# First full version of the fused S4D convolution, residual and top-2 LoRA FFN kernel, hand-synchronised over five engines

A Trainium2 kernel in raw Bass, reviewed for correctness before it was run.

## The reference

~~~python
import numpy as np
import jax
import jax.numpy as jnp
def _softmax(x, axis=-1):
    return jax.nn.softmax(x, axis=axis)
def _gelu(x):
    return jax.nn.gelu(x, approximate=True)
def _silu(x):
    return jax.nn.silu(x)
def _sigmoid(x):
    return jax.nn.sigmoid(x)
def _layernorm(x, axis=-1, eps=1e-05):
    m = jnp.mean(x, axis=axis, keepdims=True)
    v = jnp.var(x, axis=axis, keepdims=True)
    return (x - m) / jnp.sqrt(v + eps)
def _scatter_add(tgt, idx, src, axis=0):
    return tgt.at[idx].add(src)
def _segment_sum(src, seg, n):
    return jax.ops.segment_sum(src, seg, n)
kernel_name = 'mk_adaln_ffn_d1_seqx_r4_d19bf0'
def setup_inputs(seed: int=0):
    np.random.seed(seed)
    _w = jnp.asarray
    def _rec_inputs():
        import jax
        import jax.numpy as jnp
        _rk = jax.random.key(seed)
        x = -0.0003929 + 0.9999 * jax.random.normal(jax.random.fold_in(_rk, 1), (128, 64, 1024), jnp.float32)
        _lenS = 64 - jax.random.randint(jax.random.fold_in(_rk, 7), (128,), 0, max(1, 64 // 4) + 1, jnp.int32)
        _lenS2 = 64 - jax.random.randint(jax.random.fold_in(_rk, 8), (128,), 0, max(1, 64 // 4) + 1, jnp.int32)
        itok_B_8_3872 = jax.random.randint(jax.random.fold_in(_rk, 11), (128,), 8, 3873, jnp.int32)
        return (x, itok_B_8_3872)
    x, itok_B_8_3872 = _rec_inputs()
    def _L0_cond_setup():
        import math
        import jax, jax.numpy as jnp
        import numpy as np
        H, N, B, L = (64, 64, 16, 1024)
        DT_MIN, DT_MAX = (0.001, 0.1)
        def _get_kernel(log_dt, C, log_A_real, A_imag, length):
            Cc = C[..., 0] + 1j * C[..., 1]
            dt = jnp.exp(log_dt)
            A = -jnp.exp(log_A_real) + 1j * A_imag
            dtA = A * dt[:, None]
            P = dtA[:, :, None] * jnp.arange(length, dtype=jnp.float32)
            Cs = Cc * (jnp.exp(dtA) - 1.0) / A
            K = 2.0 * jnp.einsum('hn,hnl->hl', Cs, jnp.exp(P)).real
            return K
        key = jax.random.key(seed)
        ks = jax.random.split(key, 6)
        u = jax.random.normal(ks[0], (B, H, L), dtype=jnp.float32)
        length = jax.random.randint(ks[1], (B,), 0, L)
        log_dt = jax.random.uniform(ks[2], (H,), dtype=jnp.float32) * (math.log(DT_MAX) - math.log(DT_MIN)) + math.log(DT_MIN)
        C = jax.random.normal(ks[3], (H, N, 2), dtype=jnp.float32)
        log_A_real = jnp.log(0.5 * jnp.ones((H, N), dtype=jnp.float32))
        A_imag = math.pi * jnp.broadcast_to(jnp.arange(N, dtype=jnp.float32), (H, N))
        D = jax.random.normal(ks[4], (H,), dtype=jnp.float32)
        return {'u': u, 'length': length, 'log_dt': log_dt, 'C': C, 'log_A_real': log_A_real, 'A_imag': A_imag, 'D': D}
    _L0_cond_all = _L0_cond_setup()
    _L0_cond_in = {k: v for k, v in _L0_cond_all.items() if k in ('log_dt', 'C', 'log_A_real', 'A_imag', 'D')}
    del _L0_cond_all
    def _L0_ffn_setup():
        import jax, jax.numpy as jnp
        import numpy as np
        NUM_EXPERTS = 8
        TOP_K = 2
        RANK = 16
        LORA_ALPHA = 32
        SCALING = LORA_ALPHA / RANK
        key = jax.random.key(seed)
        ks = jax.random.split(key, 6)
        B, S, D_IN, D_OUT = (4, 512, 1024, 1024)
        x = jax.random.normal(ks[0], (B, S, D_IN), dtype=jnp.float32)
        W_base = jax.random.normal(ks[1], (D_OUT, D_IN), dtype=jnp.float32) * 0.02
        b_base = jax.random.normal(ks[2], (D_OUT,), dtype=jnp.float32) * 0.02
        W_router = jax.random.normal(ks[3], (NUM_EXPERTS, D_IN), dtype=jnp.float32) * 0.02
        A = jax.random.normal(ks[4], (NUM_EXPERTS, RANK, D_IN), dtype=jnp.float32) * 0.02
        Bm = jax.random.normal(ks[5], (D_OUT, RANK), dtype=jnp.float32) * 0.02
        Bm = jnp.broadcast_to(Bm, (NUM_EXPERTS, D_OUT, RANK)) * jnp.arange(1, NUM_EXPERTS + 1, dtype=jnp.float32)[:, None, None] * 0.2
        return {'x': x, 'W_base': W_base, 'b_base': b_base, 'W_router': W_router, 'A': A, 'B': Bm}
    _L0_ffn_all = _L0_ffn_setup()
    _L0_ffn_in = {k: v for k, v in _L0_ffn_all.items() if k in ('W_base', 'b_base', 'W_router', 'A', 'B')}
    del _L0_ffn_all
    return {'x': x, 'itok_B_8_3872': itok_B_8_3872, 'L0_cond_log_dt': _L0_cond_in['log_dt'], 'L0_cond_C': _L0_cond_in['C'], 'L0_cond_log_A_real': _L0_cond_in['log_A_real'], 'L0_cond_A_imag': _L0_cond_in['A_imag'], 'L0_cond_D': _L0_cond_in['D'], 'L0_ffn_W_base': _L0_ffn_in['W_base'], 'L0_ffn_b_base': _L0_ffn_in['b_base'], 'L0_ffn_W_router': _L0_ffn_in['W_router'], 'L0_ffn_A': _L0_ffn_in['A'], 'L0_ffn_B': _L0_ffn_in['B']}
def reference(x, itok_B_8_3872, L0_cond_log_dt, L0_cond_C, L0_cond_log_A_real, L0_cond_A_imag, L0_cond_D, L0_ffn_W_base, L0_ffn_b_base, L0_ffn_W_router, L0_ffn_A, L0_ffn_B):
    import jax
    import jax.numpy as jnp
    def _L0_cond_ref(u, length, log_dt, C, log_A_real, A_imag, D):
        import math
        import jax, jax.numpy as jnp
        import numpy as np
        H, N, B, L = (64, 64, 16, 1024)
        DT_MIN, DT_MAX = (0.001, 0.1)
        def _get_kernel(log_dt, C, log_A_real, A_imag, length):
            Cc = C[..., 0] + 1j * C[..., 1]
            dt = jnp.exp(log_dt)
            A = -jnp.exp(log_A_real) + 1j * A_imag
            dtA = A * dt[:, None]
            P = dtA[:, :, None] * jnp.arange(length, dtype=jnp.float32)
            Cs = Cc * (jnp.exp(dtA) - 1.0) / A
            K = 2.0 * jnp.einsum('hn,hnl->hl', Cs, jnp.exp(P)).real
            return K
        Bq, Hq, Lq = u.shape
        mask = (jnp.arange(Lq) < length[:, None]).astype(u.dtype)
        u_m = u * mask[:, None, :]
        kernel = _get_kernel(log_dt, C, log_A_real, A_imag, Lq)
        n = 2 * Lq
        k_f = jnp.fft.rfft(kernel, n=n)
        u_f = jnp.fft.rfft(u_m, n=n)
        y = jnp.fft.irfft(u_f * k_f, n=n)[..., :Lq]
        y = y + u_m * D[:, None]
        return y * mask[:, None, :]
    def _L0_ffn_ref(x, W_base, b_base, W_router, A, B):
        import jax, jax.numpy as jnp
        import numpy as np
        NUM_EXPERTS = 8
        TOP_K = 2
        RANK = 16
        LORA_ALPHA = 32
        SCALING = LORA_ALPHA / RANK
        bs, seq, d_in = x.shape
        T = bs * seq
        xf = x.reshape(T, d_in)
        base = xf @ W_base.T + b_base
        logits = xf @ W_router.T
        rw, sel = jax.lax.top_k(logits, TOP_K)
        rw = jax.nn.softmax(rw, axis=-1)
        onehot = jax.nn.one_hot(sel, NUM_EXPERTS, dtype=rw.dtype)
        w = jnp.einsum('tk,tke->te', rw, onehot)
        h = jnp.einsum('td,erd->ter', xf, A)
        lora = jnp.einsum('ter,te,eor->to', h, w, B) * SCALING
        return (base + lora).reshape(bs, seq, -1)
    x = x + _L0_ffn_ref(_L0_cond_ref(x, itok_B_8_3872, L0_cond_log_dt, L0_cond_C, L0_cond_log_A_real, L0_cond_A_imag, L0_cond_D), L0_ffn_W_base, L0_ffn_b_base, L0_ffn_W_router, L0_ffn_A, L0_ffn_B)
    return x
_drawn_inputs = setup_inputs
def setup_inputs(seed=0):
    import zlib
    import numpy as np
    out = dict(_drawn_inputs(seed))
    spreads = {'L0_cond_log_A_real': (-0.6931471824645996, 0.2)}
    factors = {'L0_ffn_b_base': 4.058}
    for name, (base, spread) in spreads.items():
        noise = np.random.default_rng([zlib.crc32(name.encode()), seed]).standard_normal(out[name].shape)
        drawn = base * np.exp(spread * noise) if base else spread * noise
        out[name] = jnp.asarray(drawn.astype(out[name].dtype))
    for name, factor in factors.items():
        out[name] = (out[name] * factor).astype(out[name].dtype)
    return out
~~~

## The kernel

A first version; none has passed the check yet.

The kernel builds the S4D convolution kernel on chip from two small sine and decay tables, stores it zero-padded in DRAM, and reads it back per head as Toeplitz blocks. Each head's masked input is transposed, convolved on TensorE, masked again, and passed through one matmul that gives base output, LoRA-A output and router logits. Top-2 routing runs on VectorE, and the LoRA-B product accumulates into the same PSUM banks before the residual and bias are added. Matmul operands are split into float32r high and low parts so that three products approach fp32 accuracy, and the head loop is software-pipelined with semaphores.

~~~python
from contextlib import ExitStack
import math
import numpy as np
import concourse.bass as bass
from concourse import mybir
F32 = mybir.dt.float32
F32R = mybir.dt.float32r
I32 = mybir.dt.int32
AX_X = mybir.AxisListType.X
ALU = mybir.AluOpType
ACT = mybir.ActivationFunctionType
P = 128
BANK = 512
MAGIC = 1.5 * 2.0 ** 23
LOG2E = 1.0 / math.log(2.0)
LN2_HI = 0.693359375
LN2_LO = math.log(2.0) - LN2_HI
TWO_PI_1 = 6.28125
TWO_PI_2 = math.floor((2 * math.pi - TWO_PI_1) * 2.0 ** 20) / 2.0 ** 20
TWO_PI_3 = 2 * math.pi - TWO_PI_1 - TWO_PI_2
PI_BELOW = 3.1415925
def s4d_lora_ffn(nc, x, lengths, log_dt, C, log_A_real, A_imag, D, W_base, b_base, W_router, A_lora, B_lora, out):
    B, H, L = x.shape
    N = A_imag.shape[1]
    E, R, _ = A_lora.shape
    O = W_base.shape[0]
    ER = E * R
    NC = L // P
    HALF = NC // 2
    HC = HALF * P
    assert B == P and ER == P and 2 * N == P and HC == BANK and O == L and H % 4 == 0
    SCALING = 32.0 / R
    COLS = O + ER + E
    SEG = [0, 388, 776, COLS]
    LSEG = [0, 388, 776, O]
    A0, R0 = O - SEG[2], O + ER - SEG[2]
    PW = 32
    NA = L // PW
    HP = H // 2
    Q4 = P // NA
    H8 = HP // Q4
    PAD = P
    ROW = PAD + L
    XS = 4
    TS = 2
    UNROLL = 4
    ROUTE_STEPS = 10
    k_dram = nc.dram_tensor("k_split_dram", [H, 2, ROW], F32, kind="Internal")
    with ExitStack() as ctx:
        def sb(name, shape, dt):
            return ctx.enter_context(nc.sbuf_tensor(name, shape, dt))
        def sem(name):
            return ctx.enter_context(nc.semaphore(name))
        w_hi = sb("w_hi", [P, NC, COLS], F32R)
        w_lo = sb("w_lo", [P, NC, COLS], F32R)
        b2_hi = sb("b2_hi", [P, O], F32R)
        b2_lo = sb("b2_lo", [P, O], F32R)
        bias_rows = sb("bias_rows", [P, O], F32)
        mask_rows = sb("mask_rows", [P, L], F32)
        mask_cols = sb("mask_cols", [P, NC, P], F32)
        ident = sb("ident", [P, P], F32)
        lower = sb("lower", [P, E, E], F32)
        rank_limit = sb("rank_limit", [P, E], F32)
        half_pi = sb("half_pi", [P, 1], F32)
        x_slot = sb("x_slot", [P, XS, L], F32)
        xm = sb("xm", [P, L], F32)
        u_hi = sb("u_hi", [P, NC, P], F32R)
        u_lo = sb("u_lo", [P, NC, P], F32R)
        ym = sb("ym", [P, NC, P], F32)
        y_hi = sb("y_hi", [P, NC, P], F32R)
        y_lo = sb("y_lo", [P, NC, P], F32R)
        toep = sb("toep", [P, TS, 2, L], F32R)
        logit = sb("logit", [P, E], F32)
        top = sb("top", [P, 1], F32)
        below = sb("below", [P, E], F32)
        weight = sb("weight", [P, E], F32)
        before = sb("before", [P, E, E], F32)
        balance = sb("balance", [P, E, E], F32)
        rank = sb("rank", [P, E], F32)
        gate = sb("gate", [P, E], F32)
        total = sb("total", [P, 1], F32)
        hw = sb("hw", [P, E, R], F32)
        hwt_hi = sb("hwt_hi", [P, P], F32R)
        hwt_lo = sb("hwt_lo", [P, P], F32R)
        w_stage = sb("w_stage", [P, 2, L], F32)
        theta = sb("theta", [P, HP, 2 * PW], F32)
        turns = sb("turns", [P, HP, 2 * PW], F32)
        magn = sb("magn", [P, HP, 2 * PW], F32)
        tab_re = sb("tab_re", [P, HP, 2 * PW], F32)
        tab_im = sb("tab_im", [P, HP, 2 * PW], F32)
        pos = sb("pos", [P, 2, PW], F32)
        coef = sb("coef", [P, 4, HP], F32)
        nat4 = sb("nat4", [N, 4, 2, N], F32)
        lin = sb("lin", [H, N + 1], F32)
        aim = sb("aim", [H, N], F32)
        cc = sb("cc", [H, N, 2], F32)
        small = [sb(f"small{i}", [H, N + 1], F32) for i in range(10)]
        ki = sb("ki", [H, N + 1], I32)
        len_col = sb("len_col", [P, 1], I32)
        len_colf = sb("len_colf", [P, 1], F32)
        len_row = sb("len_row", [P, P], I32)
        len_rowf = sb("len_rowf", [P, P], F32)
        chunk_pos = sb("chunk_pos", [P, NC], F32)
        d_tile = sb("d_tile", [P, H], F32)
        xm_reversed = bass.AP(xm, P - 1, [[L, P], [P, NC], [-1, P]])
        kf = ym[:, 0:HALF, :].rearrange("p c n -> p (c n)").rearrange("p (a h n) -> p a h n", a=2, h=H8)
        zeros = y_hi[0:H, 0:2, :]
        k_split = y_lo[:].rearrange("p c n -> p (c n)").rearrange("p (s a h n) -> p s a h n", s=2, a=2, h=H8)
        ps_base = [ctx.enter_context(nc.psum_tensor(f"ps_base{s}", [P, BANK], F32)) for s in range(3)]
        ps_y = [ctx.enter_context(nc.psum_tensor(f"ps_y{s}", [P, BANK], F32)) for s in range(2)]
        ps_u = [ctx.enter_context(nc.psum_tensor(f"ps_u{s}", [P, BANK], F32)) for s in range(2)]
        ps_h = ctx.enter_context(nc.psum_tensor("ps_h", [P, BANK], F32))
        params_in = sem("params_in")
        lens_in = sem("lens_in")
        bias_in = sem("bias_in")
        d_in = sem("d_in")
        stage_in = [sem(f"stage_in{i}") for i in range(4)]
        router_in = sem("router_in")
        const_ready = sem("const_ready")
        zeros_ready = sem("zeros_ready")
        lens_float = sem("lens_float")
        masks_ready = sem("masks_ready")
        pool_chain = sem("pool_chain")
        dve_chain = sem("dve_chain")
        half_angle = sem("half_angle")
        half_sin = sem("half_sin")
        nat_ready = sem("nat_ready")
        nat_turned = sem("nat_turned")
        coef_ready = sem("coef_ready")
        decay_arg = sem("decay_arg")
        decay_ready = sem("decay_ready")
        angle_ready = sem("angle_ready")
        sincos_ready = sem("sincos_ready")
        tables_ready = sem("tables_ready")
        k_done = sem("k_done")
        k_ready = sem("k_ready")
        k_stored = sem("k_stored")
        wt_turned = sem("wt_turned")
        wt_hi_ready = sem("wt_hi_ready")
        wt_lo_ready = sem("wt_lo_ready")
        x_loaded = [sem(f"x_loaded{i}") for i in range(XS)]
        toep_loaded = [sem(f"toep_loaded{i}") for i in range(TS)]
        stored = [sem(f"stored{i}") for i in range(XS)]
        x_masked = sem("x_masked")
        x_biased = sem("x_biased")
        u_turned = sem("u_turned")
        u_hi_ready = sem("u_hi_ready")
        u_lo_ready = sem("u_lo_ready")
        conv_done = sem("conv_done")
        y_masked = sem("y_masked")
        y_hi_ready = sem("y_hi_ready")
        y_lo_ready = sem("y_lo_ready")
        base_done = sem("base_done")
        route_chain = sem("route_chain")
        below_ready = sem("below_ready")
        weight_ready = sem("weight_ready")
        hw_ready = sem("hw_ready")
        hw_turned = sem("hw_turned")
        hwt_hi_ready = sem("hwt_hi_ready")
        hwt_lo_ready = sem("hwt_lo_ready")
        lora_done = sem("lora_done")
        out_ready = [sem(f"out_ready{s}") for s in range(3)]
        NB = O // P
        stage = [w_stage[:, 0, :], w_stage[:, 1, :], x_slot[:, 2, :], x_slot[:, 3, :]]
        router_stage = xm[0:E, :]
        blocks = [(W_base[P * i:P * (i + 1), :], P * i) for i in range(NB)]
        blocks.append((A_lora.rearrange("e r d -> (e r) d"), O))
        units = [(stage[i % 4], col, c0, P) for i, (_, col) in enumerate(blocks) for c0 in (0, HALF)]
        B_UNIT = len(units)
        NUNITS = B_UNIT + 3
        b_slot = len(blocks) % 4
        unit_bank = [ps_y[0], ps_y[1], ps_u[0], ps_u[1]]
        EARLY = 4
        def weight_unit(eng, u):
            if u >= 4:
                eng.wait_ge(wt_hi_ready, u - 3)
                eng.wait_ge(wt_lo_ready, u - 3)
            bank = unit_bank[u % 4]
            if u < B_UNIT:
                src, _, c0, _ = units[u]
                blk = u // 2
                eng.wait_ge(stage_in[blk % 4], 16 * (blk // 4 + 1))
                for k in range(HALF):
                    mm = eng.transpose(bank[:, k * P:(k + 1) * P], src[:, (c0 + k) * P:(c0 + k + 1) * P], ident[:])
            elif u < B_UNIT + 2:
                half = u - B_UNIT
                eng.wait_ge(stage_in[b_slot], 16 * (len(blocks) // 4) + 16 * E)
                for k in range(HALF):
                    c = half * HALF + k
                    mm = eng.transpose(bank[:, k * P:(k + 1) * P], stage[b_slot][:, c * P:(c + 1) * P], ident[:])
            else:
                eng.wait_ge(router_in, 16)
                for c in range(NC):
                    mm = eng.transpose(bank[:, c * E:(c + 1) * E], router_stage[:, c * P:(c + 1) * P],
                                       ident[0:E, 0:E])
            mm.then_inc(wt_turned, 1)
        def unit_views(u):
            bank = unit_bank[u % 4]
            if u < B_UNIT:
                _, col, c0, n = units[u]
                src = bank[:].rearrange("p (c n) -> p c n", c=HALF)
                return src, w_hi[:, c0:c0 + HALF, col:col + n], w_lo[:, c0:c0 + HALF, col:col + n], 1.0
            if u < B_UNIT + 2:
                at = (u - B_UNIT) * HC
                return bank[:], b2_hi[:, at:at + HC], b2_lo[:, at:at + HC], SCALING
            src = bank[:, 0:NC * E].rearrange("p (c n) -> p c n", c=NC)
            return src, w_hi[:, :, O + ER:COLS], w_lo[:, :, O + ER:COLS], 1.0
        def weight_hi(eng, u):
            eng.wait_ge(wt_turned, u + 1)
            src, hi, _, factor = unit_views(u)
            eng.activation(hi, src, ACT.Copy, scale=factor).then_inc(wt_hi_ready, 1)
        def weight_lo(eng, u):
            eng.wait_ge(wt_hi_ready, u + 1)
            src, hi, lo, factor = unit_views(u)
            eng.scalar_tensor_tensor(out=lo, in0=src, scalar=factor, in1=hi.bitcast(F32),
                                     op0=ALU.mult, op1=ALU.subtract).then_inc(wt_lo_ready, 1)
        def toeplitz_source(h):
            return bass.AP(k_dram, h * (2 * ROW) + PAD - (P - 1), [[1, P], [ROW, 2], [1, L]])
        block = ctx.enter_context(nc.Block())
        @block.sync
        def _(sp):
            sp.dma_start(lin[:, 0:N], log_A_real).then_inc(params_in, 16)
            sp.dma_start(lin[:, N:N + 1], log_dt.rearrange("(h o) -> h o", o=1)).then_inc(params_in, 16)
            sp.dma_start(aim[:], A_imag).then_inc(params_in, 16)
            sp.dma_start(cc[:], C).then_inc(params_in, 16)
            sp.dma_start(len_col[:], lengths.rearrange("(b o) -> b o", o=1)).then_inc(lens_in, 16)
            sp.dma_start(len_row[:], bass.AP(lengths.tensor, 0, [[0, P], [1, B]])).then_inc(lens_in, 16)
            for i in range(2):
                sp.dma_start(stage[i], blocks[i][0]).then_inc(stage_in[i], 16)
            for h in range(2):
                sp.dma_start(x_slot[:, h, :], x[:, h, :]).then_inc(x_loaded[h], 16)
            for i in range(2, 4):
                sp.dma_start(stage[i], blocks[i][0]).then_inc(stage_in[i], 16)
            sp.dma_start(router_stage, W_router).then_inc(router_in, 16)
            sp.dma_start(bias_rows[:], bass.AP(b_base.tensor, 0, [[0, P], [1, O]])).then_inc(bias_in, 16)
            for q in range(Q4):
                sp.dma_start(d_tile[NA * q:NA * q + 1, :], D.rearrange("(o h) -> o h", o=1)).then_inc(d_in, 16)
            sp.wait_ge(zeros_ready, 1)
            sp.dma_start(bass.AP(k_dram, 0, [[2 * ROW, H], [ROW, 2], [1, PAD]]), zeros.bitcast(F32)).then_inc(k_stored, 16)
            for i in range(4, 4 + EARLY // 2):
                sp.wait_ge(wt_turned, 2 * (i - 4) + 2)
                sp.dma_start(stage[i % 4], blocks[i][0]).then_inc(stage_in[i % 4], 16)
            sp.wait_ge(k_ready, 2)
            for q in range(Q4):
                for part in range(2):
                    for par in range(2):
                        dst = bass.AP(k_dram, (2 * q + par) * 2 * ROW + part * ROW + PAD,
                                      [[PW, NA], [2 * Q4 * 2 * ROW, H8], [1, PW]])
                        sp.dma_start(dst, k_split[NA * q:NA * (q + 1), part, par, :, :].bitcast(F32)).then_inc(k_stored, 16)
            sp.wait_ge(k_stored, 16 * (4 * Q4 + 1))
            for h in range(TS):
                sp.dma_start(toep[:, h, :, :].bitcast(F32), toeplitz_source(h)).then_inc(toep_loaded[h], 16)
            for i in range(4 + EARLY // 2, len(blocks)):
                sp.wait_ge(wt_turned, 2 * (i - 4) + 2)
                sp.dma_start(stage[i % 4], blocks[i][0]).then_inc(stage_in[i % 4], 16)
            i = len(blocks)
            sp.wait_ge(wt_turned, 2 * (i - 4) + 2)
            for e in range(E):
                dst = stage[b_slot].rearrange("p (c e r) -> p c e r", c=NB, e=E)[:, :, e, :]
                sp.dma_start(dst, B_lora[e].rearrange("(c p) r -> p c r", p=P)).then_inc(stage_in[b_slot], 16)
            sp.wait_ge(wt_turned, B_UNIT + 2)
            for h in range(2, XS):
                sp.dma_start(x_slot[:, h, :], x[:, h, :]).then_inc(x_loaded[h], 16)
            with sp.Fori(0, H // UNROLL - 1) as t:
                for j in range(UNROLL):
                    i = UNROLL * t + j
                    sp.wait_ge(conv_done, 2 * i + 2)
                    sp.dma_start(toep[:, j % TS, :, :].bitcast(F32), toeplitz_source(i + TS)).then_inc(toep_loaded[j % TS], 16)
                    for s in range(3):
                        sp.wait_ge(out_ready[s], i + 1)
                    sp.dma_start(out[:, i, :], x_slot[:, j, :]).then_inc(stored[j], 16)
                    sp.wait_ge(stored[j], 16 * t + 16)
                    sp.dma_start(x_slot[:, j, :], x[:, i + XS, :]).then_inc(x_loaded[j], 16)
            for j in range(UNROLL):
                i = H - UNROLL + j
                if i + TS < H:
                    sp.wait_ge(conv_done, 2 * i + 2)
                    sp.dma_start(toep[:, j % TS, :, :].bitcast(F32), toeplitz_source(i + TS)).then_inc(toep_loaded[j % TS], 16)
                for s in range(3):
                    sp.wait_ge(out_ready[s], i + 1)
                sp.dma_start(out[:, i, :], x_slot[:, j, :]).then_inc(stored[j], 16)
            for j in range(XS):
                sp.wait_ge(stored[j], 16 * (H // XS))
        @block.gpsimd
        def _(pool):
            count = [0]
            def link(ins):
                count[0] += 1
                ins.then_inc(pool_chain, 1)
                pool.wait_ge(pool_chain, count[0])
            pool.memset(zeros.bitcast(F32), 0.0).then_inc(zeros_ready, 1)
            link(pool.memset(ident[:], 0.0))
            pool.affine_select(out=ident[:], in_=ident[:], compare_op=ALU.not_equal, fill=1.0, base=0,
                               pattern=[[-1, P]], channel_multiplier=1).then_inc(const_ready, 1)
            pool.memset(half_pi[:], math.pi / 2).then_inc(const_ready, 1)
            pool.iota(pos[:, 0, :], [[1, PW]], base=0, channel_multiplier=0,
                      allow_small_or_imprecise_dtypes=True).then_inc(const_ready, 1)
            pool.iota(pos[:, 1, :], [[PW, NA]], base=0, channel_multiplier=0,
                      allow_small_or_imprecise_dtypes=True).then_inc(const_ready, 1)
            pool.iota(chunk_pos[:], [[P, NC]], base=0, channel_multiplier=1,
                      allow_small_or_imprecise_dtypes=True).then_inc(const_ready, 1)
            pool.iota(rank_limit[:], [[1, E]], base=3 - E, channel_multiplier=0,
                      allow_small_or_imprecise_dtypes=True).then_inc(const_ready, 1)
            link(pool.memset(lower[:], 1.0))
            pool.affine_select(out=lower[:], in_=lower[:], compare_op=ALU.is_gt, fill=0.0, base=0,
                               pattern=[[1, E], [-1, E]], channel_multiplier=0).then_inc(const_ready, 1)
            link(pool.iota(mask_rows[:], [[1, L]], base=0, channel_multiplier=0,
                           allow_small_or_imprecise_dtypes=True))
            pool.wait_ge(lens_float, 2)
            link(pool.tensor_scalar(mask_rows[:], mask_rows[:], len_colf[:, 0:1], None, ALU.is_lt))
            for c in range(NC):
                ins = pool.tensor_scalar(mask_cols[:, c, :], len_rowf[:], chunk_pos[:, c:c + 1], None, ALU.is_gt)
                ins.then_inc(masks_ready, 1)
            pool.wait_ge(coef_ready, 2)
            pool.tensor_tensor(
                magn[:],
                coef[:, 0, :].unsqueeze(2).broadcast_to([P, HP, 2 * PW]),
                pos[:].rearrange("p k n -> p (k n)").unsqueeze(1).broadcast_to([P, HP, 2 * PW]),
                ALU.mult).then_inc(decay_arg, 1)
            def mask_x(i, j, loads):
                pool.wait_ge(x_loaded[j], loads)
                pool.tensor_tensor(xm_reversed, x_slot[:, j, :].rearrange("p (c n) -> p c n", c=NC),
                                   mask_rows[:].rearrange("p (c n) -> p c n", c=NC),
                                   ALU.mult).then_inc(x_masked, 1)
                pool.wait_ge(x_masked, i + 1)
                pool.tensor_tensor(x_slot[:, j, :], x_slot[:, j, :], bias_rows[:], ALU.add).then_inc(x_biased, 1)
            pool.wait_ge(wt_turned, NUNITS)
            pool.wait_ge(bias_in, 16)
            mask_x(0, 0, 16)
            for h in (1, 2):
                pool.wait_ge(u_turned, 2 * h)
                mask_x(h, h, 16)
            with pool.Fori(0, H // UNROLL - 1) as t:
                for j in range(UNROLL):
                    i = UNROLL * t + j
                    k = (j + 3) % XS
                    pool.wait_ge(u_turned, 2 * i + 6)
                    mask_x(i + 3, k, 16 * t + 16 + 16 * ((j + 3) // XS))
            i = H - UNROLL
            pool.wait_ge(u_turned, 2 * i + 6)
            mask_x(i + 3, (i + 3) % XS, 16 * (H // XS))
        @block.scalar
        def _(act):
            for u in range(EARLY):
                weight_hi(act, u)
            act.wait_ge(const_ready, 2)
            act.wait_ge(half_angle, 1)
            act.activation(small[4][:, 0:N], small[2][:, 0:N], ACT.Sin, scale=0.5).then_inc(half_sin, 1)
            act.activation(small[5][:, 0:N], small[3][:, 0:N], ACT.Sin, scale=-0.5,
                           bias=half_pi[0:H, :]).then_inc(half_sin, 1)
            act.wait_ge(decay_arg, 1)
            act.activation(magn[:], magn[:], ACT.Exp).then_inc(decay_ready, 1)
            act.wait_ge(angle_ready, 1)
            act.activation(tab_im[:], theta[:], ACT.Sin).then_inc(sincos_ready, 1)
            act.wait_ge(angle_ready, 2)
            act.activation(tab_re[:], turns[:], ACT.Sin, scale=-1.0, bias=half_pi[:]).then_inc(sincos_ready, 1)
            for u in range(EARLY, NUNITS):
                weight_hi(act, u)
            def split_u(i):
                for half in range(2):
                    act.wait_ge(u_turned, 2 * i + half + 1)
                    c = slice(half * HALF, (half + 1) * HALF)
                    act.activation(u_hi[:, c, :], ps_u[half][:].rearrange("p (c n) -> p c n", c=HALF),
                                   ACT.Copy).then_inc(u_hi_ready, 1)
            def split_y(i, half):
                act.wait_ge(y_masked, 2 * i + half + 1)
                c = slice(half * HALF, (half + 1) * HALF)
                act.activation(y_hi[:, c, :], ym[:, c, :], ACT.Copy).then_inc(y_hi_ready, 1)
            def weights(i):
                act.wait_ge(below_ready, i + 1)
                act.activation(weight[:], below[:], ACT.Exp).then_inc(weight_ready, 1)
            def split_hw(i):
                act.wait_ge(hw_turned, i + 1)
                act.activation(hwt_hi[:], ps_h[:, 0:P], ACT.Copy).then_inc(hwt_hi_ready, 1)
            split_u(0)
            split_y(0, 0)
            split_y(0, 1)
            split_u(1)
            def head(i, ahead1=True, ahead2=True):
                weights(i)
                if ahead1:
                    split_y(i + 1, 0)
                split_hw(i)
                if ahead1:
                    split_y(i + 1, 1)
                if ahead2:
                    act.wait_ge(conv_done, 2 * i + 4)
                    split_u(i + 2)
            with act.Fori(0, H // UNROLL - 1) as t:
                for j in range(UNROLL):
                    head(UNROLL * t + j)
            for i in range(H - UNROLL, H):
                head(i, i + 1 < H, i + 2 < H)
        @block.vector
        def _(dve):
            count = [0]
            def link(ins):
                count[0] += 1
                ins.then_inc(dve_chain, 1)
                dve.wait_ge(dve_chain, count[0])
            def ts(o, i, s1, s2, op0, op1):
                link(dve.tensor_scalar(o, i, s1, s2, op0, op1))
            def tt(o, a, b, op):
                link(dve.tensor_tensor(o, a, b, op))
            def stt(o, a, s, b, op0, op1):
                link(dve.scalar_tensor_tensor(out=o, in0=a, scalar=s, in1=b, op0=op0, op1=op1))
            def exponential(v, n, e_out, em1_out, k, r, p):
                ts(r, v, -87.0, 88.0, ALU.max, ALU.min)
                ts(k, r, LOG2E, MAGIC, ALU.mult, ALU.add)
                ts(k, k, -MAGIC, None, ALU.add, ALU.bypass)
                stt(r, k, -LN2_HI, r, ALU.mult, ALU.add)
                stt(r, k, -LN2_LO, r, ALU.mult, ALU.add)
                ts(p, r, 1.0 / 5040, None, ALU.mult, ALU.bypass)
                for f in (720, 120, 24, 6, 2, 1):
                    stt(p, p, 1.0 / f, r, ALU.add, ALU.mult)
                ts(ki[:, 0:n], k, 127.0, 2.0 ** 23, ALU.add, ALU.mult)
                pow2 = ki[:, 0:n].bitcast(F32)
                tt(p, p, pow2, ALU.mult)
                if e_out is not None:
                    tt(e_out, p, pow2, ALU.add)
                if em1_out is not None:
                    stt(em1_out, pow2, -1.0, p, ALU.add, ALU.add)
            def reduce_angle(r, q):
                ts(q, r, 1 / (2 * math.pi), MAGIC, ALU.mult, ALU.add)
                ts(q, q, -MAGIC, None, ALU.add, ALU.bypass)
                for part in (TWO_PI_1, TWO_PI_2, TWO_PI_3):
                    stt(r, q, -part, r, ALU.mult, ALU.add)
            dve.wait_ge(lens_in, 32)
            dve.tensor_copy(len_colf[:], len_col[:]).then_inc(lens_float, 1)
            dve.tensor_copy(len_rowf[:], len_row[:]).then_inc(lens_float, 1)
            dve.wait_ge(params_in, 64)
            s = [v[:, 0:N] for v in small]
            ex = small[6]
            exponential(lin[:], N + 1, ex[:], None, small[0][:], small[1][:], small[7][:])
            mag, dt = ex[:, 0:N], ex[:, N:N + 1]
            a_nat, w_nat = nat4[:, 0, 0, :], nat4[:, 1, 0, :]
            ts(a_nat, mag, dt, -1.0, ALU.mult, ALU.mult)
            ts(w_nat, aim[:], dt, None, ALU.mult, ALU.bypass)
            ts(s[2], w_nat, 1.0, None, ALU.mult, ALU.bypass)
            reduce_angle(s[2], s[3])
            ts(s[2], s[2], -PI_BELOW, PI_BELOW, ALU.max, ALU.min)
            dve.scalar_tensor_tensor(out=s[3], in0=s[2], scalar=-1.0, in1=s[2], op0=ALU.mult, op1=ALU.max).then_inc(half_angle, 1)
            exponential(a_nat, N, None, s[8], s[0], s[1], s[7])
            dve.wait_ge(half_sin, 2)
            sn, cs, em1 = s[4], s[5], s[8]
            tt(s[0], sn, sn, ALU.mult)
            ts(s[0], s[0], -2.0, None, ALU.mult, ALU.bypass)
            stt(s[1], s[0], 1.0, em1, ALU.add, ALU.mult)
            tt(s[1], s[1], s[0], ALU.add)
            tt(s[2], sn, cs, ALU.mult)
            stt(s[2], em1, 1.0, s[2], ALU.add, ALU.mult)
            ts(s[2], s[2], 2.0, None, ALU.mult, ALU.bypass)
            c_re, c_im = cc[:, :, 0], cc[:, :, 1]
            tt(s[3], c_re, s[1], ALU.mult)
            tt(s[4], c_im, s[2], ALU.mult)
            tt(s[3], s[3], s[4], ALU.subtract)
            tt(s[4], c_re, s[2], ALU.mult)
            tt(s[5], c_im, s[1], ALU.mult)
            tt(s[4], s[4], s[5], ALU.add)
            tt(s[0], mag, mag, ALU.mult)
            tt(s[1], aim[:], aim[:], ALU.mult)
            tt(s[0], s[0], s[1], ALU.add)
            link(dve.reciprocal(s[0], s[0]))
            tt(s[1], s[4], aim[:], ALU.mult)
            tt(s[2], s[3], mag, ALU.mult)
            tt(s[1], s[1], s[2], ALU.subtract)
            tt(s[2], s[3], aim[:], ALU.mult)
            tt(s[5], s[4], mag, ALU.mult)
            stt(s[2], s[2], -1.0, s[5], ALU.mult, ALU.subtract)
            stt(nat4[:, 2, 0, :], s[1], 2.0, s[0], ALU.mult, ALU.mult)
            stt(nat4[:, 3, 0, :], s[2], 2.0, s[0], ALU.mult, ALU.mult)
            dve.tensor_copy(nat4[:, :, 1, :], nat4[:, :, 0, :]).then_inc(nat_ready, 1)
            dve.wait_ge(nat_turned, 1)
            turned = ps_h[:, 0:4 * H].rearrange("p (k h two) -> p k h two", k=4, two=2)
            dve.tensor_copy(coef[0:N, :, :], turned[0:N, :, :, 0]).then_inc(coef_ready, 1)
            dve.tensor_copy(coef[N:P, :, :], turned[N:P, :, :, 1]).then_inc(coef_ready, 1)
            dve.wait_ge(coef_ready, 2)
            dve.wait_ge(const_ready, 7)
            tt(theta[:], coef[:, 1, :].unsqueeze(2).broadcast_to([P, HP, 2 * PW]),
               pos[:].rearrange("p k n -> p (k n)").unsqueeze(1).broadcast_to([P, HP, 2 * PW]), ALU.mult)
            reduce_angle(theta[:], turns[:])
            link(dve.tensor_scalar(theta[:], theta[:], -PI_BELOW, PI_BELOW, ALU.max, ALU.min))
            dve.scalar_tensor_tensor(out=turns[:], in0=theta[:], scalar=-1.0, in1=theta[:], op0=ALU.mult,
                                     op1=ALU.max).then_inc(angle_ready, 2)
            dve.wait_ge(decay_ready, 1)
            dve.wait_ge(sincos_ready, 1)
            tt(tab_im[:], tab_im[:], magn[:], ALU.mult)
            dve.wait_ge(sincos_ready, 2)
            tt(tab_re[:], tab_re[:], magn[:], ALU.mult)
            e_re, e_im = tab_re[:, :, PW:2 * PW], tab_im[:, :, PW:2 * PW]
            x_re, x_im, tmp = theta[:, :, 0:PW], theta[:, :, PW:2 * PW], turns[:, :, 0:PW]
            k_re = coef[:, 2, :].unsqueeze(2).broadcast_to([P, HP, PW])
            k_im = coef[:, 3, :].unsqueeze(2).broadcast_to([P, HP, PW])
            tt(x_re, e_re, k_re, ALU.mult)
            tt(tmp, e_im, k_im, ALU.mult)
            tt(x_re, x_re, tmp, ALU.subtract)
            tt(x_im, e_im, k_re, ALU.mult)
            tt(tmp, e_re, k_im, ALU.mult)
            dve.scalar_tensor_tensor(out=x_im, in0=x_im, scalar=-1.0, in1=tmp, op0=ALU.mult,
                                     op1=ALU.subtract).then_inc(tables_ready, 1)
            dve.wait_ge(k_done, 1)
            for par in range(2):
                link(dve.tensor_copy(kf[:, par, :, :],
                                     ps_base[par][:, 0:H8 * PW].rearrange("p (h n) -> p h n", h=H8)))
            dve.wait_ge(d_in, 16 * Q4)
            d_view = d_tile[:].rearrange("p (g q a) -> p q a g", q=Q4, a=2)
            for q in range(Q4):
                row = slice(NA * q, NA * q + 1)
                tt(kf[row, :, :, 0], kf[row, :, :, 0], d_view[row, q], ALU.add)
            dve.tensor_copy(k_split[:, 0], kf).then_inc(k_ready, 1)
            dve.wait_ge(k_ready, 1)
            dve.tensor_tensor(k_split[:, 1], kf, k_split[:, 0].bitcast(F32), ALU.subtract).then_inc(k_ready, 1)
            for u in range(NUNITS):
                weight_lo(dve, u)
            def split_u(i):
                for half in range(2):
                    dve.wait_ge(u_hi_ready, 2 * i + half + 1)
                    c = slice(half * HALF, (half + 1) * HALF)
                    dve.tensor_tensor(u_lo[:, c, :], ps_u[half][:].rearrange("p (c n) -> p c n", c=HALF),
                                      u_hi[:, c, :].bitcast(F32), ALU.subtract).then_inc(u_lo_ready, 1)
            def mask_y(i, half):
                dve.wait_ge(conv_done, 2 * i + half + 1)
                c = slice(half * HALF, (half + 1) * HALF)
                dve.tensor_tensor(ym[:, c, :], ps_y[half][:].rearrange("p (c n) -> p c n", c=HALF),
                                  mask_cols[:, c, :], ALU.mult).then_inc(y_masked, 1)
            def split_y(i, half):
                dve.wait_ge(y_hi_ready, 2 * i + half + 1)
                c = slice(half * HALF, (half + 1) * HALF)
                dve.tensor_tensor(y_lo[:, c, :], ym[:, c, :], y_hi[:, c, :].bitcast(F32),
                                  ALU.subtract).then_inc(y_lo_ready, 1)
            def route(i):
                done = [0]
                def then(ins):
                    done[0] += 1
                    ins.then_inc(route_chain, 1)
                    dve.wait_ge(route_chain, ROUTE_STEPS * i + done[0])
                dve.wait_ge(base_done, i + 1)
                then(dve.tensor_copy(logit[:], ps_base[2][:, R0:R0 + E]))
                then(dve.tensor_reduce(top[:], logit[:], AX_X, ALU.max))
                dve.tensor_scalar(below[:], logit[:], top[:, 0:1], None, ALU.subtract).then_inc(below_ready, 1)
                then(dve.tensor_tensor(before[:], logit[:].unsqueeze(1).broadcast_to([P, E, E]),
                                       logit[:].unsqueeze(2).broadcast_to([P, E, E]), ALU.is_ge))
                then(dve.tensor_tensor(before[:], before[:], lower[:], ALU.mult))
                then(dve.tensor_tensor(balance[:], before[:], before[:].rearrange("p e f -> p f e"), ALU.subtract))
                then(dve.tensor_reduce(rank[:], balance[:], AX_X, ALU.add))
                then(dve.tensor_tensor(gate[:], rank[:], rank_limit[:], ALU.is_lt))
                dve.wait_ge(weight_ready, i + 1)
                then(dve.tensor_tensor(gate[:], gate[:], weight[:], ALU.mult))
                then(dve.tensor_reduce(total[:], gate[:], AX_X, ALU.add))
                then(dve.reciprocal(total[:], total[:]))
                assert done[0] == ROUTE_STEPS
                dve.scalar_tensor_tensor(out=hw[:], in0=ps_base[2][:, A0:A0 + ER].rearrange("p (e r) -> p e r", e=E),
                                         scalar=total[:, 0:1], in1=gate[:].unsqueeze(2).broadcast_to([P, E, R]),
                                         op0=ALU.mult, op1=ALU.mult).then_inc(hw_ready, 1)
            def split_hw(i):
                dve.wait_ge(hwt_hi_ready, i + 1)
                dve.tensor_tensor(hwt_lo[:], ps_h[:, 0:P], hwt_hi[:].bitcast(F32),
                                  ALU.subtract).then_inc(hwt_lo_ready, 1)
            def sum_out(i, j):
                dve.wait_ge(x_biased, i + 1)
                for s_ in range(3):
                    dve.wait_ge(lora_done, 3 * i + s_ + 1)
                    a, b = LSEG[s_], LSEG[s_ + 1]
                    dve.tensor_tensor(x_slot[:, j, a:b], ps_base[s_][:, 0:b - a], x_slot[:, j, a:b],
                                      ALU.add).then_inc(out_ready[s_], 1)
            dve.wait_ge(masks_ready, NC)
            split_u(0)
            mask_y(0, 0)
            split_y(0, 0)
            mask_y(0, 1)
            split_y(0, 1)
            split_u(1)
            def head(i, j, ahead1=True, ahead2=True):
                route(i)
                if ahead1:
                    mask_y(i + 1, 0)
                    split_y(i + 1, 0)
                split_hw(i)
                if ahead1:
                    mask_y(i + 1, 1)
                sum_out(i, j)
                if ahead1:
                    split_y(i + 1, 1)
                if ahead2:
                    split_u(i + 2)
            with dve.Fori(0, H // UNROLL - 1) as t:
                for j in range(UNROLL):
                    head(UNROLL * t + j, j)
            for i in range(H - UNROLL, H):
                head(i, i % XS, i + 1 < H, i + 2 < H)
        @block.tensor
        def _(pe):
            pe.wait_ge(const_ready, 1)
            for u in range(EARLY):
                weight_unit(pe, u)
            pe.wait_ge(nat_ready, 1)
            for k in range(4):
                mm = pe.transpose(ps_h[:, k * H:(k + 1) * H], nat4[:, k, :, :].rearrange("h two n -> h (two n)"),
                                  ident[0:H, 0:H])
            mm.then_inc(nat_turned, 1)
            pe.wait_ge(tables_ready, 1)
            for par in range(2):
                rows = slice(N * par, N * (par + 1))
                for hp in range(HP):
                    q, h8 = hp % Q4, hp // Q4
                    dst = ps_base[par][NA * q:NA * (q + 1), h8 * PW:(h8 + 1) * PW]
                    pe.matmul(dst, theta[rows, hp, 0:PW], tab_re[rows, hp, 0:PW], start=True, stop=False)
                    mm = pe.matmul(dst, theta[rows, hp, PW:2 * PW], tab_im[rows, hp, 0:PW], start=False, stop=True)
            mm.then_inc(k_done, 1)
            for u in range(EARLY, NUNITS):
                weight_unit(pe, u)
            pe.wait_ge(wt_lo_ready, NUNITS)
            def turn_x(i):
                pe.wait_ge(x_masked, i + 1)
                pe.wait_ge(u_hi_ready, 2 * i)
                pe.wait_ge(u_lo_ready, 2 * i)
                for half in range(2):
                    for k in range(HALF):
                        c = half * HALF + k
                        mm = pe.transpose(ps_u[half][:, k * P:(k + 1) * P], xm[:, c * P:(c + 1) * P], ident[:])
                    mm.then_inc(u_turned, 1)
            def conv_lag(j, half, d):
                j0 = max(0, half * HALF - d)
                j1 = (half + 1) * HALF - d
                o0 = (j0 + d - half * HALF) * P
                dst = ps_y[half][:, o0:BANK]
                last_d = (half + 1) * HALF - 1
                terms = ((0, u_hi), (0, u_lo), (1, u_hi))
                for n, (part, u) in enumerate(terms):
                    mm = pe.matmul(dst, toep[:, j % TS, part, d * P:(d + 1) * P], u[:, j0:j1, :],
                                   start=(d == 0 and n == 0), stop=(d == last_d and n == 2))
                return mm
            def conv(i, j, loads, middle=None):
                pe.wait_ge(toep_loaded[j % TS], loads)
                pe.wait_ge(u_hi_ready, 2 * i + 2)
                pe.wait_ge(u_lo_ready, 2 * i + 2)
                for d in range(HALF):
                    mm = conv_lag(j, 0, d)
                mm.then_inc(conv_done, 1)
                for d in range(NC):
                    mm = conv_lag(j, 1, d)
                    if middle is not None and d == 3:
                        middle()
                mm.then_inc(conv_done, 1)
            def linear(i):
                for s in range(3):
                    pe.wait_ge(out_ready[s], i)
                for c in range(NC):
                    if c % HALF == 0:
                        pe.wait_ge(y_hi_ready, 2 * i + c // HALF + 1)
                        pe.wait_ge(y_lo_ready, 2 * i + c // HALF + 1)
                    for n, (y, w) in enumerate(((y_hi, w_hi), (y_hi, w_lo), (y_lo, w_hi))):
                        for s in range(3):
                            mm = pe.matmul(ps_base[s][:, 0:SEG[s + 1] - SEG[s]], y[:, c, :],
                                           w[:, c, SEG[s]:SEG[s + 1]], start=(c == 0 and n == 0),
                                           stop=(c == NC - 1 and n == 2))
                mm.then_inc(base_done, 1)
            def turn_hw(i):
                pe.wait_ge(hw_ready, i + 1)
                pe.transpose(ps_h[:, 0:P], hw[:].rearrange("p e r -> p (e r)"), ident[:]).then_inc(hw_turned, 1)
            def lora(i):
                pe.wait_ge(hwt_hi_ready, i + 1)
                pe.wait_ge(hwt_lo_ready, i + 1)
                for s in range(3):
                    a, b = LSEG[s], LSEG[s + 1]
                    for n, (h, w) in enumerate(((hwt_hi, b2_hi), (hwt_hi, b2_lo), (hwt_lo, b2_hi))):
                        mm = pe.matmul(ps_base[s][:, 0:b - a], h[:], w[:, a:b], start=False, stop=(n == 2),
                                       skip_group_check=True)
                    mm.then_inc(lora_done, 1)
            turn_x(0)
            conv(0, 0, 16)
            turn_x(1)
            with pe.Fori(0, H // UNROLL - 1) as t:
                for j in range(UNROLL):
                    i = UNROLL * t + j
                    linear(i)
                    conv(i + 1, j + 1, 32 * t + 16 * ((j + 1) // TS + 1), middle=lambda: turn_hw(i))
                    lora(i)
                    turn_x(i + 2)
            for i in range(H - UNROLL, H):
                linear(i)
                if i + 1 < H:
                    conv(i + 1, i + 1, 16 * ((i + 1) // TS + 1), middle=lambda: turn_hw(i))
                else:
                    turn_hw(i)
                lora(i)
                if i + 2 < H:
                    turn_x(i + 2)
_INS = ['x', 'itok_B_8_3872', 'L0_cond_log_dt', 'L0_cond_C', 'L0_cond_log_A_real', 'L0_cond_A_imag', 'L0_cond_D',
        'L0_ffn_W_base', 'L0_ffn_b_base', 'L0_ffn_W_router', 'L0_ffn_A', 'L0_ffn_B']
def kernel(**inputs):
    import concourse.bacc as _bacc
    from concourse.bass_utils import run_bass_kernel_spmd as _run
    nc = _bacc.Bacc("TRN2", target_bir_lowering=False, num_devices=1)
    arrays, args = {}, []
    for name in _INS:
        a = np.ascontiguousarray(inputs[name])
        arrays[f"in_{name}_dram"] = a
        args.append(nc.dram_tensor(f"in_{name}_dram", a.shape, mybir.dt.from_np(a.dtype), kind="ExternalInput").ap())
    args.append(nc.dram_tensor("out_0_dram", inputs['x'].shape, F32, kind="ExternalOutput").ap())
    s4d_lora_ffn(nc, *args)
    r = _run(nc, [arrays], core_ids=[0])
    return r.results[0]["out_0_dram"]
~~~

## The check

The check is the build for the chip, then a run in the instruction-level simulator with its race detector on. The run must end, and the outputs must be finite and agree with the reference within bounds. The ways it can end:

A. it passes
B. a data race: two accesses to the same memory (SBUF, PSUM or DRAM) that nothing orders, a PSUM bank conflict among them
C. a semaphore race: a wait that different increments can meet, or an increment or clear that is not ordered with a wait and can change what the wait sees
D. deadlock or hang: instructions wait on each other for ever, whether the build finds the cycle, the simulator stops, or the run times out
E. NaN or inf turns up in an output or on the way
F. wrong values: finite, but they differ from the reference by more than the check allows
G. a read of memory that was never written or still holds another tile's data, or an access out of bounds
H. the build refuses the kernel: no space, an operand or instruction that the hardware rules do not allow, or a check of the builder such as low-precision accumulation
I. the chip stops the program with an error

## The review, before the run

**Space.** The SBUF tensors sum to 212,260 bytes per partition, or about 212,736 if each is padded to 32 bytes. The Trainium skill's SBUF page gives about 208 KiB usable, which is 212,992. It fits with almost no slack. PSUM is 3+2+2+1 = 8 banks.

**Weight preparation.** There are 9 blocks, so `B_UNIT` = 18 and `NUNITS` = 21.
- Unit u reuses its bank only after `wt_hi_ready` and `wt_lo_ready` reach u-3.
- Stage reloads wait for `2 * (i - 4) + 2`, so the old block is fully transposed. `b_slot` = 1, and its wait of 32+128 = 160 is the full total.
- x_slot 2 and 3 are refilled only after `wt_turned` reaches 20. `xm`, which holds the router rows, is rewritten only after 21.

**Borrowed buffers.**
- Zeros sit in `y_hi`, `k_split` in `y_lo` and `kf` in `ym`. Their first real rewrites come after `conv_done`. That follows `toep_loaded`, which follows the wait on `k_stored` for 16·17, the total of all 17 stores.
- `chunk_pos` and `pos` are read on Pool without their own wait. Later `link` waits on the same in-order engine cover them.

**Head loop.**
- conv(i+1) overwrites `ps_y` after linear(i) has waited for both `y_lo_ready` halves, hence after `mask_y`.
- `u_hi` is rewritten after `conv_done` 2i+4.
- `ps_u` is rewritten after `u_hi_ready` and `u_lo_ready` reach 2i.
- `ps_base` is rewritten after `out_ready[s]` reaches i.
- `ps_h` and `hwt_*` are guarded through `hw_ready`, `hw_turned` and lora(i).
- ACT reads each shared bank first and DVE waits for its semaphore, so no bank has two engines at once.

**Counts.**
- Item m = 4t+j+1 needs toep load m//2+1, which matches `32 * t + 16 * ((j + 1) // TS + 1)`.
- The `x_loaded` count `16 * t + 16 + 16 * ((j+3) // XS)` equals 16·(m//4+1) for m = i+3, and the last item needs 256.
- `route_chain` gains exactly 10 per head.
- Loops cover i = 0..59 and tails 60..63. Refills stop at item 63.

**Deadlock.** `turn_hw(i)` in the middle of conv(i+1) needs route(i), which needs only base_done(i) and ACT `weights(i)`. DVE `split_hw(i)` comes after `mask_y(i+1, 0)`, whose conv half finishes before the middle hook. No cycle appears, in the prologue or the tail.

**Layout.**
- `xm_reversed` gives x[c·128+127-p], and the Toeplitz row gives K[d·128+m+p-127], so l-s is right. The highest address is 1+127+1023 = 1151, below 1152.
- The PSUM slices agree: A0 = 248, R0 = 376, and LSEG widths are 388, 388 and 248.
- The head index is 8·h8+2q+par in the K matmul, the store and `d_view` alike.
- rank < e-5 is the stable top-2 test.
- `start` covers a whole bank in the conv. The LoRA matmuls accumulate on columns that linear has written.

**Uninitialised reads.** Only rows 0, 32, 64 and 96 of `d_tile` are loaded, and only those are read. Every column of `w_hi`, `b2_hi` and the K banks that is read is written first.

**Numerics.**
- The largest table angle is about 198·0.1·992, roughly 19,600, so q is near 3,126. Its products with the first two 2π parts are exact in fp32.
- Sine arguments are clamped below π. The exponential's 2^k bits are exact.
- expm1 and the division by A follow the reference algebra.
- Dropping low·low costs little. A near-tie routing flip is possible but unlikely.

**Least trust.** `toep` is a float32r matmul operand, yet it is filled by a DMA through `.bitcast(F32)`. The values were rounded when `k_split` was written, and the Trainium skill's DMA page explains the bitcast, since a float32r destination would count as a cast. A builder that insists on a rounding producer would still refuse it. Smaller build doubts are:
- the tight SBUF total;
- the register-valued offset in `bass.AP(k_dram, ...)`;
- a 3-D moving operand against a 2-D output;
- `then_inc(angle_ready, 2)` on a compute instruction;
- the -1 step in `xm_reversed`.

None of these is contradicted by a stated rule strongly enough to expect a refusal.

Chances: A 52%, B 6%, C 3%, D 4%, E 2%, F 11%, G 3%, H 18%, I 1%.

Forecast: A.

## The result

The version passed the check.

## Why

One run is shown, and it passed. No earlier try and no run with a part left out is printed, so what follows is a reading of the code that agrees with that result.

**Borrowed buffers.** The zero padding sits in `y_hi`, `k_split` in `y_lo` and `kf` in `ym`. SP issues one zero store and 4·2·2 = 16 tap stores, and `sp.wait_ge(k_stored, 16 * (4 * Q4 + 1))` asks for 272, the whole sum. Toeplitz loads follow that wait, conv(0) follows the loads, and the first head's writes to all three buffers follow `conv_done`. A wait for 256 could pass with a store still in flight, leaving taps or padding not yet written, or an unordered overwrite (not run).

**The sine tables.** `theta` and `turns` are reused for the coefficient products. DVE writes `x_re` only after `dve.wait_ge(sincos_ready, 2)`, when both Sin activations have read their inputs. Stopping at 1 would leave `turns` open to overwriting while ScalarE reads it (not run).

**PSUM groups in the K build.** Eight `h8` groups share each bank and quadrant, and each begins with `start=True`. That clears the accumulate bits of the whole bank in that quadrant but keeps the data. It is harmless because each group's second matmul directly follows its first. On a chip, issuing all real products before all imaginary ones would make the later matmuls overwrite all but the newest group's sum (not run).

**LoRA onto the base result.** `lora` uses `start=False` on columns that `linear` wrote in the same head. In the third bank it covers columns 0 to 247. LoRA-A sits at 248 to 375 and the logits at 376 to 383, so they are not touched. DVE's read of LoRA-A precedes `hw_ready`, which leads through `hw_turned` to the waits in `lora`.

**Single-buffered operands.** conv(i+1) rewrites `ps_y` after `linear(i)` has waited for both halves of `y_lo_ready`, hence after `mask_y(i)`. That wait also covers the reads of `ym`. `ym`, `y_hi` and `y_lo` are rewritten only after `conv_done` from conv(i+1), which follows the wait and the matmuls of `linear(i)` that read `y_hi` and `y_lo` in TensorE's order. `xm` is rewritten for item i+3 only at `u_turned` 2i+6, when item i+2 is turned. `u_hi` is rewritten after `conv_done` 2i+4, when conv(i+1) is over.

**Counts.** For item 4t+j+1 the Toeplitz wait is `32 * t + 16 * ((j + 1) // TS + 1)`, one load per two items. Each load is issued only after the earlier one on its semaphore was consumed, so two transfers never fill one count together. `route_chain` has ten linked steps per head, which the assert checks.

**Routing.** `balance` sums to (f<e with l_f ≥ l_e) minus (f>e with l_e ≥ l_f). The stable rank adds E-1-e, so rank below 2 means a balance below e-5, which is `base=3 - E`.

**Phase error.** The largest angle is about 19,600 rad, where half an fp32 unit is about 0.001 rad. It occurs only near dt = 0.1 and late positions. At a decay rate near 0.5 the amplitude there is about e^-50, so an error of that size does not reach the output.

The run does not settle how near any routing choice came to a tie, how much error margin was left, or whether these exact waits were all needed.

## On a chip

The Trainium skill's page "ScalarE: Activation LUTs" reports exp up to 165 ULP off on trn2, and nothing shown says how closely the simulator models Exp, Sin or float32r matmul rounding. The error margin and any near-tie in the top-2 choice therefore stay open on a chip.

## The review in hindsight

The forecast was right. What decided it was counting each wait against its increments and tracing each reuse to a guard, such as `k_stored` "the total of all 17 stores" and `ps_y` being rewritten "after linear(i) has waited for both `y_lo_ready` halves".

Three places were passed over. The review says "`start` covers a whole bank in the conv" but does not examine the K build, where many `start=True` groups share one bank and quadrant; the pairwise issue order makes that safe. It does not follow the reuse of `theta` and `turns` past the Sin activations. It checks that the reduction products are exact but not the rounding of the angle before reduction, whose effect at the largest angles the decay makes negligible.

Of the 18% put on a build refusal, the main part rested on the DMA into `toep` through `.bitcast(F32)`. The build accepted it, and the review itself had noted that the values were already rounded in `k_split`. No stated rule was against it, but one pass does not show whether that share was too large.

## What to carry to other kernels

When a large buffer is lent to a setup phase, follow its first real rewrite back to a wait for the full sum of every DMA that used it. When several accumulation groups share one PSUM bank and quadrant, check that each group is finished before the next one's start flag, because that flag clears the accumulate bits of the whole bank there. In a pipelined loop, write each wait as a function of the item number and check it in the prologue, in the loop and in the tail.
